# A change to a kernel

A Trainium2 kernel in raw Bass. Each change is traced through the code before it is run; then its result is given, and at the end why.

## The inputs

The reference program's inputs, by name, type and shape:

~~~text
x: float32 [1250, 768]
src: int32 [21250]
dst: int32 [21250]
edge_type_8: int32 [21250]
L0_gnn_W1: float32 [8, 768, 768]
L0_gnn_root1: float32 [768, 768]
L0_gnn_b1: float32 [768]
L0_gnn_W2: float32 [8, 768, 768]
L0_gnn_root2: float32 [768, 768]
L0_gnn_b2: float32 [768]
~~~

## The kernel

This version passes the check below. Parts that the changes do not touch are left out, as marked.

~~~python
import math
from contextlib import ExitStack
import concourse.bass as bass
from concourse import mybir
def rgcn_residual_layernorm(nc, x, src, dst, etype, w_all, b1, b2, out):
    f32, f32r, bf16, i32 = mybir.dt.float32, mybir.dt.float32r, mybir.dt.bfloat16, mybir.dt.int32
    ALU, ACT, AX = mybir.AluOpType, mybir.ActivationFunctionType, mybir.AxisListType
    N, D = x.shape
    E = src.shape[0]
    Q = w_all.shape[0]
    R = Q // 2 - 1
    P = 128
    K = D // P
    HALF = D // 2
    T = -(-N // P)
    ROWS = [min(P, N - t * P) for t in range(T)]
    LOG_P = P.bit_length() - 1
    EP = max(p for p in range(1, P + 1) if E % p == 0)
    EJ = E // EP
    NB = R * T
    SEG = 2 * T
    def bucket_tiles(t):
        mean = ROWS[t] * E / N / R
        return math.ceil((mean + 3 * math.sqrt(mean)) / P)
    BT = bucket_tiles(0)
    BT_LAST = bucket_tiles(T - 1)
    assert all(bucket_tiles(t) == BT for t in range(T - 1)) and BT_LAST <= BT
    RT = BT * (T - 1) + BT_LAST
    MAIN = R * RT
    SPILL = -(-E // P)
    COLS = MAIN + SPILL
    FIRST = [BT * t for t in range(T)]
    END = FIRST[1:] + [RT]
    SLOT = [i % BT for i in range(RT)]
    NSPLIT = BT
    NRAW = 6
    RAW_USES = [len(range(s, RT, NRAW)) for s in range(NRAW)]
    IDX_CUT = (RT + 1) // 2
    STEPS = 2 * T
    BANKS = 4
    CJ = 10
    CHUNKS = EJ // CJ
    ROOT1 = R // 2
    MEAN1 = R
    ROOT2 = R + 1
    MEAN2 = Q - 1
    NEAR = 5
    EPS = 1e-5
    assert T % 2 == 0 and STEPS % BANKS == 0 and EJ % CJ == 0 and CHUNKS <= STEPS and R == 8 and T == 10
    ctx = ExitStack()
    with ctx:
        def sb(name, shape, dt=f32):
            return ctx.enter_context(nc.sbuf_tensor(name, shape, dt))
        def sem(name):
            return ctx.enter_context(nc.semaphore(name))
        y = nc.dram_tensor("y", (R * N, D), f32).ap()
        table = nc.dram_tensor("edge_table", (P * COLS, 2), i32).ap()
# ... lines 58 to 75 left out
        before = sb("before", [P, P], bf16)
# ... lines 77 to 94 left out
        def at(name, shape, dt, offset):
            return nc.alloc_sbuf_tensor_at(name, shape, dt, offset=base + offset * 4)
        A0, G0, X0 = 0, T * D, (T + NRAW + 2 * NSPLIT) * D
        acc = at("acc", [P, T, D], f32, A0)
        raw = at("raw", [P, NRAW, D], f32, G0)
        g_high = at("g_high", [P, NSPLIT, D], f32r, G0 + NRAW * D)
        g_low = at("g_low", [P, NSPLIT, D], f32r, G0 + (NRAW + NSPLIT) * D)
        x_rows = at("x_rows", [P, 2, D], f32, X0)
        is_key = at("is_key", [EP, NB, EJ], bf16, G0)
        assert NB * EJ * 2 <= (NRAW + 2 * NSPLIT) * D * 4
        ranks = at("ranks", [EP, SEG, EJ], f32, A0)
        go_on = at("go_on", [EP, SEG, EJ], bf16, A0 + SEG * EJ)
        EF = A0 + -(-SEG * EJ * 3 // 16) * 8
        edge_f = at("edge_f", [EP, 12, EJ], f32, EF)
        assert EF + 12 * EJ <= T * D
        dst_hot = at("dst_hot", [EP, 2, CJ, P], bf16, X0)
        assert 2 * CJ * P * 2 <= 2 * D * 4
        prod = ctx.enter_context(nc.psum_tensor("prod", [P, BANKS, 512], f32))
        agg = ctx.enter_context(nc.psum_tensor("agg", [P, 2, 2, 512], f32))
        consts_set = sem("consts_set")
        keys_loaded = sem("keys_loaded")
        x_copied = sem("x_copied")
        relu_done = sem("relu_done")
        h_stored = sem("h_stored")
        x_loaded = [sem(f"x_loaded{s}") for s in range(2)]
        bias_loaded = sem("bias_loaded")
        table_cleared = sem("table_cleared")
        dve_step = sem("dve_step")
        pool_step = sem("pool_step")
        rows_counted = sem("rows_counted")
        rows_summed = sem("rows_summed")
        flags_counted = sem("flags_counted")
        flags_summed = sem("flags_summed")
        positions_ready = sem("positions_ready")
        scattered = sem("scattered")
        table_loaded = sem("table_loaded")
        index_loaded = sem("index_loaded")
        hot_ready = sem("hot_ready")
        chunk_counted = sem("chunk_counted")
        transposed = sem("transposed")
        h_high_ready = sem("h_high_ready")
        h_low_ready = sem("h_low_ready")
        w_loaded = sem("w_loaded")
        w_high_ready = sem("w_high_ready")
        w_low_ready = sem("w_low_ready")
        prod_done = sem("prod_done")
        y_staged = sem("y_staged")
        y_stored = [sem(f"y_stored{s}") for s in range(BANKS)]
        root_kept = sem("root_kept")
        raw_loaded = [sem(f"raw_loaded{s}") for s in range(NRAW)]
        high_ready = sem("high_ready")
        low_ready = sem("low_ready")
        one_hot_ready = sem("one_hot_ready")
        tile_used = sem("tile_used")
        bucket_added = sem("bucket_added")
        residual_loaded = [sem(f"residual_loaded{s}") for s in range(2)]
        x_biased = sem("x_biased")
        residual_added = sem("residual_added")
        var_ready = sem("var_ready")
        std_ready = sem("std_ready")
        normed = sem("normed")
        out_stored = sem("out_stored")
        spill_copied = [sem(f"spill_copied{l}") for l in range(2)]
        spill_shifted = [sem(f"spill_shifted{l}") for l in range(2)]
        spill_loaded = [sem(f"spill_loaded{l}") for l in range(2)]
        spill_high = [sem(f"spill_high{l}") for l in range(2)]
        spill_low = [sem(f"spill_low{l}") for l in range(2)]
        spill_hot = [sem(f"spill_hot{l}") for l in range(2)]
        spill_summed = [sem(f"spill_summed{l}") for l in range(2)]
        spill_added = [sem(f"spill_added{l}") for l in range(2)]
        spill_averaged = [sem(f"spill_averaged{l}") for l in range(2)]
        spill_turned = [sem(f"spill_turned{l}") for l in range(2)]
        spill_turned_high = [sem(f"spill_turned_high{l}") for l in range(2)]
        spill_turned_low = [sem(f"spill_turned_low{l}") for l in range(2)]
        spill_multiplied = [sem(f"spill_multiplied{l}") for l in range(2)]
        def unit(q, h):
            return 2 * q + h
        def stored_before(layer, r):
            return layer * (R - 1) + r - 1
        def two_relations(g, r):
            return lambda s: [("sum", g + s // T, r + s // T, s % T)]
        def one_relation(g, r):
            return lambda s: [("sum", g, r, t) for t in range(T) if s == min(2 * t + 3, STEPS - 1)]
        def averaging(g, r, n):
            def actions(s):
                todo = [("sum", g, r, s - 2)] if 2 <= s < T + 2 else []
                for t in ((s - T - 1,) if s < STEPS - 1 else (T - 2, T - 1)):
                    if t >= 0:
                        todo.append(("average", g + 1, 0, t))
                    if t >= 1:
                        todo.append(("turn", n, None, t - 1))
                return todo
            return actions
        def completing(s):
            todo = [("turn", 1, None, T - 1)] if s == 0 else []
            todo.append(("sum", R - 2 + s // T, R - 2 + s // T, s % T))
            return todo + ([("turn", 2, None, s - T - 1)] if s > T else [])
        def last_turn(s):
            return [("turn", 2, None, T - 1)] if s == 0 else []
        def finishing(s):
            if s == 0:
                return [("turn", 3, None, T - 1)]
            return [("sum", 2 * R - 1, R - 1, s - 3)] if 3 <= s < T + 3 else []
        SPILL_STEP = (T - 1, 2)
        def banks(shift, turning=False):
            return lambda s: 2 + s % 2 if turning and s >= T else (s + shift) % BANKS
        block = ctx.enter_context(nc.Block())
        @block.sync
        def _(sp):
            def load_unit(q, h):
                u = unit(q, h)
                if not (isinstance(q, int) and u == 0):
                    sp.wait_ge(w_high_ready, u)
                    sp.wait_ge(w_low_ready, u)
                w = w_all[bass.ds(q, 1), :, h * HALF:(h + 1) * HALF].rearrange("o (k p) n -> p (o k) n", p=P)
                sp.dma_start(w_raw[:], w).then_inc(w_loaded, 16)
            def store_y(yc, r, s):
                h, t = divmod(s, T)
                sp.wait_ge(y_staged, STEPS * yc + s + 1)
                sp.dma_start(y[bass.ds(r * N + t * P, ROWS[t]), h * HALF:(h + 1) * HALF],
                             y_stage[0:ROWS[t], s % BANKS, :]).then_inc(y_stored[s % BANKS], 16)
            def relation(q, yc, r):
                for s in range(STEPS):
                    store_y(yc, r, s)
                    if s == 4:
                        load_unit(q + 1, 0)
                    if s == 14:
                        load_unit(q + 1, 1)
            for n, a in enumerate((dst, etype, src)):
                sp.dma_start(edge_i[:, n, :], a.rearrange("(p j) -> p j", p=EP)).then_inc(keys_loaded, 16)
            load_unit(0, 0)
            for t in range(T):
                if t >= 2:
                    sp.wait_ge(transposed, 2 * (t - 1))
                sp.dma_start(x_rows[0:ROWS[t], t % 2, :],
                             x[t * P:t * P + ROWS[t], :]).then_inc(x_loaded[t % 2], 16)
            load_unit(0, 1)
            for n, b in enumerate((b1, b2)):
                sp.dma_start(bias[:, n, :], b.rearrange("(o n) -> o n", o=1).to_broadcast([P, D]))\
                    .then_inc(bias_loaded, 16)
            sp.wait_ge(consts_set, 1)
            sp.dma_start(table.rearrange("(p c) w -> p (c w)", p=P),
                         edges[:].rearrange("p c w -> p (c w)")).then_inc(table_cleared, 16)
            sp.dma_start(y[0:N, :], x).then_inc(x_copied, 16)
            with sp.Fori(0, ROOT1) as q:
                relation(q, q, q + 1)
            load_unit(ROOT1 + 1, 0)
            sp.wait_ge(scattered, 16 * EJ)
            sp.dma_start(edges[:].rearrange("p c w -> p (c w)"),
                         table.rearrange("(p c) w -> p (c w)", p=P)).then_inc(table_loaded, 16)
            load_unit(ROOT1 + 1, 1)
            with sp.Fori(ROOT1 + 1, R) as q:
                relation(q, q - 1, q)
            load_unit(ROOT2, 0)
            load_unit(ROOT2, 1)
            for t in range(T):
                sp.wait_ge(relu_done, t + 1)
                sp.dma_start(y[t * P:t * P + ROWS[t], :], acc[0:ROWS[t], t, :]).then_inc(h_stored, 16)
            load_unit(ROOT2 + 1, 0)
            load_unit(ROOT2 + 1, 1)
            sp.wait_ge(transposed, 4 * T)
            for t in range(T):
                if t >= 2:
                    sp.wait_ge(residual_added, t - 1)
                sp.dma_start(x_rows[0:ROWS[t], t % 2, :],
                             x[t * P:t * P + ROWS[t], :]).then_inc(residual_loaded[t % 2], 16)
                for s in (2 * t, 2 * t + 1):
                    store_y(R - 1, 1, s)
                    if s == 4:
                        load_unit(ROOT2 + 2, 0)
                    if s == 14:
                        load_unit(ROOT2 + 2, 1)
            with sp.Fori(2, R) as r:
                relation(r + ROOT2, stored_before(1, r), r)
            for t in range(T):
                sp.wait_ge(normed, t + 1)
                sp.dma_start(out[t * P:t * P + ROWS[t], :], acc[0:ROWS[t], t, :]).then_inc(out_stored, 16)
            sp.wait_ge(out_stored, 16 * T)
        @block.gpsimd
        def _(pool):
            steps = [0]
            def link(ins):
                steps[0] += 1
                ins.then_inc(pool_step, 1)
                pool.wait_ge(pool_step, steps[0])
# ... lines 280 to 294 left out
            def low_of_unit(q, h):
                u = unit(q, h)
                pool.wait_ge(w_high_ready, u + 1)
                pool.tensor_tensor(w_low[:, h], w_raw[:], w_high[:, h].bitcast(f32), ALU.subtract)\
                    .then_inc(w_low_ready, 1)
            def wait_both(semaphore, value):
                value = value if isinstance(value, int) else pool.snap(pool.to_reg(value))
                pool.wait_ge(table_loaded, 16)
                pool.wait_ge(semaphore, value)
            def load_index(part, r, count):
                buf, first = ((index_a, 0), (index_b, IDX_CUT))[part]
                n = buf.shape[1]
                pool.tensor_copy(buf[:], edges[:, bass.ds(r * RT + first, n), 0]).then_inc(index_loaded, 1)
                wait_both(index_loaded, count)
            def wait_y(layer, r):
                for s in range(BANKS):
                    pool.wait_ge(y_stored[s], 16 * (STEPS // BANKS) * (stored_before(layer, r) + 1))
            def gather(g, r, i, written, following):
# ... lines 313 to 315 left out
                if i == NRAW + 1:
                    load_index(1, r, 2 * g + 2)
                if i == IDX_CUT + NRAW + 1 and following is not None:
                    load_index(0, following, 2 * g + 3)
                col = index_a[:, i:i + 1] if i < IDX_CUT else index_b[:, i - IDX_CUT:i - IDX_CUT + 1]
                pool.indirect_dma_start(raw[:, slot, :], None, y[0:written * N, :],
                                        bass.IndirectOffsetOnAxis(ap=col, axis=0),
                                        bounds_check=row_limit, oob_is_err=False)\
                    .then_inc(raw_loaded[slot], 16)
            def gather_relation(g, r, following, written=R):
                for i in range(RT):
                    gather(g, r, i, written, following)
            def gather_spilled(layer, g):
                pool.wait_ge(low_ready, NRAW + RT * g)
                n = pool.value_load(spill_n[0:1, 0:1], min_val=0, max_val=SPILL)
                with pool.If(n > 0):
                    wait_y(layer, R - 1)
                    with pool.Fori(0, n) as i:
                        pool.wait_ge(spill_added[layer], NB * i + 1)
                        pool.tensor_copy(spill_index[:], edges[:, bass.ds(i + MAIN, 1), 0])\
                            .then_inc(spill_copied[layer], 1)
                        wait_both(spill_copied[layer], i + 1)
                        pool.indirect_dma_start(raw[:, 0, :], None, y,
                                                bass.IndirectOffsetOnAxis(ap=spill_index[:], axis=0),
                                                bounds_check=row_limit, oob_is_err=False)\
                            .then_inc(spill_loaded[layer], 16)
                    pool.wait_ge(spill_added[layer], NB * n + 1)
                pool.end_ifs()
            for u in range(NEAR):
                low_of_unit(u // 2, u % 2)
            pool.wait_ge(table_cleared, 16)
            pool.wait_ge(positions_ready, 1)
            for j in range(EJ):
                pool.indirect_dma_start(table, bass.IndirectOffsetOnAxis(ap=position[:, j:j + 1], axis=0),
                                        payload[:, j, :], None).then_inc(scattered, 16)
            pool.wait_ge(scattered, 16 * EJ)
            pool.wait_ge(chunk_counted, CHUNKS)
            link(pool.memset(raw[:], 0.0))
            pool.wait_ge(table_loaded, 16)
            load_index(0, 1, 1)
            pool.wait_ge(x_copied, 16)
            wait_y(0, ROOT1)
            with pool.Fori(0, ROOT1) as g:
                gather_relation(g, g + 1, g + 2, ROOT1 + 1)
            wait_y(0, ROOT1 + 1)
            gather_relation(R - 4, R - 3, 0, R - 2)
            gather_relation(R - 3, 0, R - 2, R - 2)
            wait_y(0, R - 2)
            gather_relation(R - 2, R - 2, R - 1, R - 1)
            gather_spilled(0, R - 1)
            wait_y(0, R - 1)
            gather_relation(R - 1, R - 1, 1)
            for t in range(T):
                pool.wait_ge(residual_loaded[t % 2], 16 * (t // 2 + 1))
                pool.wait_ge(bias_loaded, 32)
                pool.tensor_tensor(x_rows[:, t % 2, :], x_rows[:, t % 2, :], bias[:, 1, :], ALU.add)\
                    .then_inc(x_biased, 1)
            with pool.Fori(1, R - 2) as r:
                wait_y(1, r)
                gather_relation(r + R - 1, r, r + 1)
            wait_y(1, R - 2)
            gather_relation(2 * R - 3, R - 2, 0)
            pool.wait_ge(h_stored, 16 * T)
            gather_relation(2 * R - 2, 0, R - 1)
            gather_spilled(1, 2 * R - 1)
            wait_y(1, R - 1)
            gather_relation(2 * R - 1, R - 1, None)
        @block.scalar
        def _(act):
            def high_of_unit(q, h):
                u = unit(q, h)
                act.wait_ge(w_loaded, 16 * (u + 1))
                if not (isinstance(q, int) and q == 0):
                    act.wait_ge(prod_done, T * (u - 1))
                act.activation(w_high[:, h], w_raw[:], ACT.Copy).then_inc(w_high_ready, 1)
            def high_of_tile(g, i):
                slot = i % NRAW
                act.wait_ge(raw_loaded[slot], 16 * (RAW_USES[slot] * g + i // NRAW + 1))
                prev = i - NSPLIT if i >= NSPLIT else max(range(SLOT[i], RT, NSPLIT)) - RT
                act.wait_ge(tile_used, NSPLIT + RT * g + prev + 1)
                act.activation(g_high[:, SLOT[i], :], raw[:, slot, :], ACT.Copy).then_inc(high_ready, 1)
            def bucket(g, t):
                for i in range(FIRST[t], END[t]):
                    high_of_tile(g, i)
            def high_of_turn(n, t):
                for hh in range(2):
                    u = 2 * T * n + 2 * t + hh
                    act.wait_ge(transposed, u + 1)
                    bank = hh if n else u % BANKS
                    act.activation(h_high[:, 3 * hh:3 * hh + 3, t * P:(t + 1) * P],
                                   prod[:, bank, 0:HALF].rearrange("p (k n) -> p k n", n=P), ACT.Copy)\
                        .then_inc(h_high_ready, 1)
            def relu(t):
                act.wait_ge(bucket_added, 2 + T * (R - 1) + t + 1)
                act.wait_ge(root_kept, STEPS + T + t + 1)
                act.activation(acc[:, t, :], acc[:, t, :], ACT.Relu).then_inc(relu_done, 1)
            def stage_y(yc, k, s, bank):
                act.wait_ge(prod_done, k + 1)
                if not (isinstance(yc, int) and yc == 0 and s < BANKS):
                    act.wait_ge(y_stored[s % BANKS], 16 * ((STEPS // BANKS) * yc + s // BANKS))
                act.activation(y_stage[:, s % BANKS, :], prod[:, bank, 0:HALF], ACT.Copy)\
                    .then_inc(y_staged, 1)
            def matrix(q, yc, bank, actions=lambda s: [], more=True, spilled=None):
                for s in range(STEPS):
                    todo = actions(s)
                    sums = [a for a in todo if a[0] != "turn"]
                    for n, (what, a, _, t) in enumerate(sums[:1] + [("stage", 0, 0, 0)] + [a for a in todo if a not in sums[:1]]):
                        if what == "stage":
                            if yc is not None:
                                stage_y(yc, STEPS * q + s, s, bank(s))
                        elif what == "turn":
                            if a == 2:
                                relu(t)
                            high_of_turn(a, t)
                        else:
                            bucket(a, t)
                    if s == 1:
                        high_of_unit(q, 1)
                    if s == 11 and more:
                        high_of_unit(q + 1, 0)
                    if spilled and s == SPILL_STEP[spilled[0]]:
                        high_spilled(*spilled)
            def high_spilled(layer, g):
                act.wait_ge(positions_ready, 1)
                act.wait_ge(tile_used, NSPLIT + RT * g)
                n = act.value_load(spill_n[0:1, 0:1], min_val=0, max_val=SPILL)
                with act.If(n > 0):
                    with act.Fori(0, n) as i:
                        act.wait_ge(spill_loaded[layer], i * 16 + 16)
                        act.activation(g_high[:, 0, :], raw[:, 0, :], ACT.Copy).then_inc(spill_high[layer], 1)
                        for t in range(T):
                            act.wait_ge(spill_turned[layer], i * T + t + 1)
                            act.activation(g_high[:, 1, :].rearrange("p (c n) -> p c n", c=2),
                                           prod[:, 0:2, 0:HALF], ACT.Copy).then_inc(spill_turned_high[layer], 1)
                act.end_ifs()
            high_of_unit(0, 0)
            for t in range(T):
                high_of_turn(0, t)
            matrix(0, 0, banks(0))
            with act.Fori(1, ROOT1) as q:
                matrix(q, q, banks(0))
            high_of_unit(ROOT1, 1)
            high_of_unit(ROOT1 + 1, 0)
            with act.Fori(ROOT1 + 1, R - 1) as q:
                matrix(q, q - 1, banks(0), two_relations(2 * q - 2 * ROOT1 - 2, 0))
            matrix(R - 1, R - 2, banks(0, True), averaging(R - 4, None, 1))
            matrix(MEAN1, None, None, completing, spilled=(0, R - 1))
            matrix(ROOT2, None, None, last_turn)
            matrix(ROOT2 + 1, R - 1, banks(2))
            with act.Fori(2, R - 1) as r:
                matrix(r + ROOT2, stored_before(1, r), banks(2), one_relation(r + R - 2, None))
            matrix(MEAN2 - 1, 2 * R - 3, banks(2, True), averaging(2 * R - 3, None, 3))
            matrix(MEAN2, None, None, finishing, more=False, spilled=(1, 2 * R - 1))
            for t in range(T):
                act.wait_ge(var_ready, t + 1)
                act.activation(std[:, t % 2, 0:1], moments[:, t % 2, 1:2], ACT.Sqrt, bias=eps[:])\
                    .then_inc(std_ready, 1)
        @block.tensor
        def _(pe):
            def transpose_half(read, u, bank):
                for k in range(3):
                    c = 3 * (u % 2) + k
                    mm = pe.transpose(prod[:, bank, k * P:(k + 1) * P], read[:, c * P:(c + 1) * P], identity[:])
                mm.then_inc(transposed, 1)
            def product(q, h, t, bank):
                n = K * 3
                for k in range(K):
                    for left, right in ((h_high, w_high), (h_high, w_low), (h_low, w_high)):
                        n -= 1
                        mm = pe.matmul(prod[:, bank, 0:HALF], left[:, k, t * P:(t + 1) * P], right[:, h, k, :],
                                       start=(k == 0 and left is h_high and right is w_high), stop=(n == 0))
                return mm
            def unit_ready(q, h):
                pe.wait_ge(w_high_ready, unit(q, h) + 1)
                pe.wait_ge(w_low_ready, unit(q, h) + 1)
            def step(q, s, bank, free):
                h, t = divmod(s, T)
                if t == 0:
                    unit_ready(q, h)
                for wait in free:
                    pe.wait_ge(*wait)
                product(q, h, t, bank).then_inc(prod_done, 1)
            def bucket(g, t):
                par = t % 2
                pe.wait_ge(bucket_added, T * g + t + 1)
                pe.wait_ge(one_hot_ready, T * g + t + 1)
                last = END[t] - 1
                for i in range(FIRST[t], END[t]):
                    pe.wait_ge(low_ready, NRAW + RT * g + i + 1)
                    for part in (g_high, g_low):
                        for c in range(2):
                            mm = pe.matmul(agg[:, par, c, 0:HALF], one_hot[:, par, i - FIRST[t], :],
                                           part[:, SLOT[i], c * HALF:(c + 1) * HALF],
                                           start=(i == FIRST[t] and part is g_high),
                                           stop=(i == last and part is g_low), skip_group_check=True)
                    mm.then_inc(tile_used, 1)
            def sum_rows():
                pe.wait_ge(rows_counted, 1)
                pe.matmul(agg[:, 1, 0, 0:NB], before[0:EP, :], small_bf[0:EP, 1, :], start=True, stop=True)\
                    .then_inc(rows_summed, 1)
            def sum_flags():
                pe.wait_ge(flags_counted, 1)
                pe.matmul(agg[:, 1, 0, 0:1], before[0:EP, :], small_bf[0:EP, 2, 0:1], start=True, stop=True)
                pe.matmul(agg[:, 1, 1, 0:1], ones[0:EP, :], small_bf[0:EP, 2, 0:1], start=True, stop=True)\
                    .then_inc(flags_summed, 1)
            def sum_spilled(layer, g):
                kept_steps = STEPS * (1 + 2 * layer) + SPILL_STEP[layer] + 1
                q = (MEAN1, MEAN2)[layer]
                pe.wait_ge(positions_ready, 1)
                pe.wait_ge(bucket_added, 2 + T * g)
                n = pe.value_load(spill_n[0:1, 0:1], min_val=0, max_val=SPILL)
                def sum_bucket(i, key):
                    pe.wait_ge(spill_low[layer], i + 1)
                    pe.wait_ge(spill_hot[layer], i * NB + key + 1)
                    for part in (g_high, g_low):
                        for c in range(2):
                            mm = pe.matmul(agg[:, 0, c, 0:HALF], one_hot[:, 0, 0, :],
                                           part[:, 0, c * HALF:(c + 1) * HALF],
                                           start=part is g_high, stop=part is g_low, skip_group_check=True)
                    mm.then_inc(spill_summed[layer], 1)
                with pe.If(n > 0):
                    pe.wait_ge(root_kept, kept_steps)
                    pe.wait_ge(h_low_ready, 2 * T * (2 + 2 * layer))
                    unit_ready(q, 1)
                    with pe.Fori(0, n) as i:
                        for t in range(T):
                            sum_bucket(i, t)
                            pe.wait_ge(spill_averaged[layer], i * T + t + 1)
                            for c in range(K):
                                mm = pe.transpose(prod[:, c // 3, c % 3 * P:(c % 3 + 1) * P],
                                                  x_rows[:, 0, c * P:(c + 1) * P], identity[:])
                            mm.then_inc(spill_turned[layer], 1)
                            pe.wait_ge(spill_turned_low[layer], i * T + t + 1)
                            for h in range(2):
                                for k in range(K):
                                    cut = slice(k * P, (k + 1) * P)
                                    for left, right in ((g_high, w_high), (g_high, w_low), (g_low, w_high)):
                                        mm = pe.matmul(prod[:, 2 + h, 0:HALF], left[:, 1, cut], right[:, h, k, :],
                                                       start=(k == 0 and left is g_high and right is w_high),
                                                       stop=(k == K - 1 and left is g_low))
                            mm.then_inc(spill_multiplied[layer], 1)
                        with pe.Fori(1, R) as r:
                            for t in range(T):
                                sum_bucket(i, r * T + t)
                pe.end_ifs()
            def turn(n, t):
                if n == 2:
                    pe.wait_ge(relu_done, t + 1)
# ... lines 564 to 567 left out
                for hh in range(2):
                    u = 2 * T * n + 2 * t + hh
                    if t:
                        pe.wait_ge(h_low_ready, u - 1)
                    elif n == 2:
                        pe.wait_ge(root_kept, STEPS + T)
                    else:
                        pe.wait_ge(y_staged, STEPS * (R - 2 if n == 1 else 2 * R - 3) + T)
                    transpose_half(rows, u, hh)
            def staged(yc, turning=False):
                def free(s):
                    if isinstance(yc, int) and yc == 0 and s < BANKS:
                        return []
                    return [(y_staged, STEPS * yc + s + 1 - (2 if turning and s >= T else BANKS))]
                return free
            def kept(base, before, n=None, turning=False):
                def free(s):
                    wait = [(h_low_ready, 2 * T * n + 2 * s + 2)] if n is not None and s < T else []
                    if s < 2 and n is not None:
                        return wait + [(before[0], before[1] - 1 + s)]
                    if s < BANKS:
                        return wait + [(h_low_ready, 2 * T * (n + 1))]
                    return wait + [(root_kept, base + s + 1 - (2 if turning and s >= T else BANKS))]
                return free
            def matrix(q, bank, free, actions=lambda s: [], spilled=None, middle=None):
                for s in range(STEPS):
                    if s == T and middle:
                        middle()
                    step(q, s, bank(s), free(s))
                    for what, a, _, t in actions(s):
                        if what == "turn":
                            turn(a, t)
                        else:
                            bucket(a, t)
                    if spilled and s == SPILL_STEP[spilled[0]]:
                        sum_spilled(*spilled)
            pe.wait_ge(pool_step, 3)
            pe.wait_ge(consts_set, 1)
# ... lines 606 to 613 left out
            pe.wait_ge(h_low_ready, 2 * T)
            matrix(0, banks(0), staged(0), middle=sum_rows)
            matrix(1, banks(0), staged(1), middle=sum_flags)
            with pe.Fori(2, ROOT1) as q:
                matrix(q, banks(0), staged(q))
            for s in range(STEPS):
                step(ROOT1, s, s % BANKS, [(y_staged, STEPS * ROOT1 - BANKS + s + 1) if s < BANKS
# ... lines 621 to 629 left out
            with pe.Fori(ROOT1 + 1, R - 1) as q:
                matrix(q, banks(0), staged(q - 1), two_relations(2 * q - 2 * ROOT1 - 2, 0))
            matrix(R - 1, banks(0, True), staged(R - 2, True), averaging(R - 4, None, 1))
            matrix(MEAN1, banks(2, True), kept(STEPS, (y_staged, STEPS * (R - 1)), 1, True), completing,
                   spilled=(0, R - 1))
            matrix(ROOT2, banks(2), kept(2 * STEPS, (root_kept, 2 * STEPS), 2), last_turn)
            matrix(ROOT2 + 1, banks(2), lambda s: [(root_kept, 3 * STEPS - BANKS + s + 1)] if s < BANKS
                   else staged(R - 1)(s))
            with pe.Fori(2, R - 1) as r:
                matrix(r + ROOT2, banks(2), staged(stored_before(1, r)), one_relation(r + R - 2, None))
            matrix(MEAN2 - 1, banks(2, True), staged(2 * R - 3, True), averaging(2 * R - 3, None, 3))
            matrix(MEAN2, banks(2), kept(3 * STEPS, (y_staged, 2 * STEPS * (R - 1)), 3), finishing,
                   spilled=(1, 2 * R - 1))
        @block.vector
        def _(dve):
            steps = [0]
            def link(ins):
                steps[0] += 1
                ins.then_inc(dve_step, 1)
                dve.wait_ge(dve_step, steps[0])
            def low_of_unit(u, h=None):
                dve.wait_ge(w_high_ready, u + 1)
                if isinstance(u, int) and u == NEAR:
                    dve.wait_ge(w_low_ready, u)
                h = h if h is not None else u % 2
                dve.tensor_tensor(w_low[:, h], w_raw[:], w_high[:, h].bitcast(f32), ALU.subtract)\
                    .then_inc(w_low_ready, 1)
            def low_of_half(u, t, bank):
                k = 3 * (u % 2)
                psum = prod[:, bank, 0:HALF].rearrange("p (k n) -> p k n", n=P)
                high = h_high[:, k:k + 3, t * P:(t + 1) * P].bitcast(f32)
                low = h_low[:, k:k + 3, t * P:(t + 1) * P]
                dve.wait_ge(h_high_ready, u + 1)
                dve.tensor_tensor(low, psum, high, ALU.subtract).then_inc(h_low_ready, 1)
            def keep(k, t, h, bank, plus):
                dve.wait_ge(prod_done, k + 1)
                a = acc[:, t, h * HALF:(h + 1) * HALF]
                if plus is None:
                    ins = dve.tensor_copy(a, prod[:, bank, 0:HALF])
                else:
                    b = a if plus == "acc" else bias[:, 0, h * HALF:(h + 1) * HALF]
                    ins = dve.tensor_tensor(a, prod[:, bank, 0:HALF], b, ALU.add)
                ins.then_inc(root_kept, 1)
            def prepare(g, r, t):
                par = t % 2
                dve.wait_ge(tile_used, NSPLIT + RT * g + (END[t - 2] if t >= 2 else END[T - 2 + t] - RT))
                for i in range(FIRST[t], END[t]):
                    ins = dve.tensor_scalar(one_hot[:, par, i - FIRST[t], :], column[:],
                                            dst_flat[:, bass.ds(r * BT * T + i, 1)], None, ALU.is_equal)
                ins.then_inc(one_hot_ready, 1)
                for i in range(FIRST[t], END[t]):
                    dve.wait_ge(high_ready, RT * g + i + 1)
                    dve.tensor_tensor(g_low[:, SLOT[i], :], raw[:, i % NRAW, :],
                                      g_high[:, SLOT[i], :].bitcast(f32), ALU.subtract).then_inc(low_ready, 1)
            def add(g, r, t):
                dve.wait_ge(tile_used, NSPLIT + RT * g + END[t])
                a = acc[:, t, :].rearrange("p (c n) -> p c n", c=2)
                dve.scalar_tensor_tensor(a, agg[:, t % 2, :, 0:HALF], inv_count[:, bass.ds(r * T + t, 1)], a,
                                         ALU.mult, ALU.add).then_inc(bucket_added, 1)
            def average(g, t):
                n = 1 if g < R else 3
                dve.wait_ge(tile_used, NSPLIT + RT * g + END[t])
                if t >= 2:
                    dve.wait_ge(transposed, 2 * T * n + 2 * (t - 1))
                dve.tensor_scalar(x_rows[:, t % 2, :].rearrange("p (c n) -> p c n", c=2),
                                  agg[:, t % 2, :, 0:HALF], inv_count[:, t:t + 1], None, ALU.mult)\
                    .then_inc(bucket_added, 1)
            def added(g, t):
                dve.wait_ge(bucket_added, 2 + T * g + t + 1)
            def low_of_turn(n, t):
                for hh in range(2):
                    u = 2 * T * n + 2 * t + hh
                    low_of_half(u, t, hh if n else u % BANKS)
            def matrix(q, actions, keep_step=None, more=True, spilled=None, after=None):
                cut = SPILL_STEP[spilled[0]] if spilled else -1
                order = [(s, a[1:]) for s in range(STEPS) for a in actions(s) if a[0] != "turn"]
                ready = n = 0
                for s in range(STEPS):
                    if keep_step:
                        keep_step(s)
                    for what, *a in actions(s):
                        if what == "turn":
                            low_of_turn(a[0], a[2])
                            continue
                        ahead = n + 1 < len(order) and not (s <= cut < order[n + 1][0])
                        for m in range(ready, n + 1 + ahead):
                            prepare(*order[m][1])
                        ready = n + 1 + ahead
                        n += 1
                        if what == "average":
                            average(a[0], a[2])
                        else:
                            if keep_step:
                                dve.wait_ge(root_kept, STEPS * (1 if q == MEAN1 else 3) + (s if q == MEAN1 else a[2]) + 1)
                            add(*a)
                    if s == 2:
                        low_of_unit(unit(q, 1), 1)
                    if s == 12 and more:
                        low_of_unit(unit(q + 1, 0), 0)
                    if s == cut:
                        add_spilled(*spilled)
                    if after:
                        after(s)
            def add_spilled(layer, g):
# ... lines 734 to 737 left out
                def shift_and_sum(i, key):
                    dve.wait_ge(spill_shifted[layer], i * (NB + 1) + key + 1)
                    dve.tensor_scalar(one_hot[:, 0, 0, :], column[:], spill_gid[:], None,
                                      ALU.is_equal).then_inc(spill_hot[layer], 1)
                    dve.wait_ge(spill_hot[layer], i * NB + key + 1)
                    dve.tensor_scalar(spill_gid[:], spill_gid[:], float(-P), None, ALU.add)\
                        .then_inc(spill_shifted[layer], 1)
                    dve.wait_ge(spill_summed[layer], i * NB + key + 1)
                with dve.If(n > 0):
                    dve.wait_ge(root_kept, STEPS * (1 + 2 * layer) + SPILL_STEP[layer] + 1)
                    dve.wait_ge(transposed, 2 * T * (2 + 2 * layer))
                    with dve.Fori(0, n) as i:
# ... lines 750 to 784 left out
            F = [edge_f[:, n, :] for n in range(12)]
            TILE, DL, TYPE, SRC, KEY, ROW, GID, MPOS, CAP, FLAG, RANK, SPOS = F
            INT = [edge_i[:, n, :] for n in range(4)]
# ... lines 788 to 872 left out
            with dve.Fori(ROOT1 + 1, R - 1) as q:
                matrix(q, two_relations(2 * q - 2 * ROOT1 - 2, 2 * q - 2 * ROOT1 - 1))
            matrix(R - 1, averaging(R - 4, R - 3, 1))
            def keep_mean1(s):
                dve.wait_ge(bucket_added, 2 + T * (R - 2) + (s - T + 1 if s >= T else 0))
                keep(STEPS * MEAN1 + s, s % T, s // T, banks(2, True)(s), plus="acc")
            matrix(MEAN1, completing, keep_mean1, spilled=(0, R - 1))
            for s in range(STEPS):
                if s == 0:
                    low_of_turn(2, T - 1)
                    dve.wait_ge(transposed, 6 * T)
                    dve.wait_ge(h_stored, 16 * T)
                keep(STEPS * ROOT2 + s, s % T, s // T, banks(2)(s), plus=None)
                if s == 2:
                    low_of_unit(unit(ROOT2, 1))
# ... lines 888 to 899 left out
            with dve.Fori(2, R - 1) as r:
                matrix(r + ROOT2, one_relation(r + R - 2, r - 1))
            matrix(MEAN2 - 1, averaging(2 * R - 3, R - 2, 3))
            def norm(t):
                dve.wait_ge(std_ready, t + 1)
                link(dve.reciprocal(std[:, t % 2, 1:2], std[:, t % 2, 0:1]))
                dve.tensor_scalar(acc[:, t, :], acc[:, t, :], moments[:, t % 2, 0:1], std[:, t % 2, 1:2],
                                  ALU.subtract, ALU.mult).then_inc(normed, 1)
            def keep_mean2(s):
                dve.wait_ge(bucket_added, 2 + T * (2 * R - 1) + (s - T + 1 if s >= T else 0))
                keep(STEPS * MEAN2 + s, s % T, s // T, banks(2)(s), plus="acc")
            def layer_norm(s):
                t = s - T
                if t >= 0:
                    dve.wait_ge(root_kept, 3 * STEPS + s + 1)
                    dve.bn_stats(stats[:, t % 2, 0, :], acc[:, t, 0:HALF])
                    link(dve.bn_stats(stats[:, t % 2, 1, :], acc[:, t, HALF:D]))
                    dve.bn_aggr(moments[:, t % 2, :], stats[:, t % 2].rearrange("p c s -> p (c s)"))\
                        .then_inc(var_ready, 1)
                if t >= 1:
                    norm(t - 1)
            matrix(MEAN2, finishing, keep_mean2, more=False, spilled=(1, 2 * R - 1), after=layer_norm)
            norm(T - 1)
def kernel(x, src, dst, edge_type_8, L0_gnn_W1, L0_gnn_root1, L0_gnn_b1, L0_gnn_W2, L0_gnn_root2, L0_gnn_b2):
# ... lines 924 to 931 left out
    arrays = {f"in_{k}": np.ascontiguousarray(v) for k, v in arrays.items()}
    nc = bacc.Bacc("TRN2", target_bir_lowering=False, num_devices=1)
    args = [nc.dram_tensor(k, v.shape, mybir.dt.from_np(v.dtype), kind="ExternalInput").ap()
            for k, v in arrays.items()]
    out = nc.dram_tensor("out", x.shape, mybir.dt.float32, kind="ExternalOutput").ap()
    rgcn_residual_layernorm(nc, *args, out)
    r = run_bass_kernel_spmd(nc, [arrays], core_ids=[0])
    return r.results[0]["out"]
~~~

## The check

Each version is built for the chip and then run in the instruction-level simulator with its race detector on. The run must end, and the outputs must be finite and agree with the reference within bounds. A version can fail by a data race, a semaphore race, a deadlock, NaN or inf, wrong values, a read of memory that it has not written, or a refusal by the build. The simulator fills memory that was never written with NaN and refuses most reads of bytes that still belong to an earlier tile. The race detector takes semaphore waits and drains, with what follows from them, as order. Queue order serves between TensorE's matmuls and transposes, except in the row-tile case below; on another engine it does not order a compute instruction's write after an earlier compute instruction's read, whatever the distance. It also counts as data races, when nothing orders them, two engines on one PSUM bank and 32-partition quadrant, reads included; two matmuls from different row tiles of one tiling mode into one bank and quadrant; and two Pool instructions in which different Q7 cores both read or both write the same 16 partitions, the cores being counted from each operand's start partition. A wait on an engine's compute instruction covers its earlier compute instructions. Most reads of SBUF or PSUM bytes last written under another tensor's name are refused, padding included.

## Change 1, to the kernel above

~~~diff
--- before.py
+++ after.py
@@ -177,18 +177,16 @@
             return lambda s: [("sum", g, r, t) for t in range(T) if s == min(2 * t + 3, STEPS - 1)]
         def averaging(g, r, n):
             def actions(s):
-                todo = [("sum", g, r, s - 2)] if 2 <= s < T + 2 else []
-                for t in ((s - T - 1,) if s < STEPS - 1 else (T - 2, T - 1)):
-                    if t >= 0:
-                        todo.append(("average", g + 1, 0, t))
-                    if t >= 1:
-                        todo.append(("turn", n, None, t - 1))
+                todo = [("sum", g, r, t) for t in range(T) if s == 2 + (4 * t + 3) // 5]
+                if s >= T:
+                    todo.append(("average", g + 1, 0, s - T))
+                if s > T:
+                    todo.append(("turn", n, None, s - T - 1))
                 return todo
             return actions
         def completing(s):
-            todo = [("turn", 1, None, T - 1)] if s == 0 else []
-            todo.append(("sum", R - 2 + s // T, R - 2 + s // T, s % T))
-            return todo + ([("turn", 2, None, s - T - 1)] if s > T else [])
+            turn = [("turn", 1, None, T - 1)] if s == 0 else [("turn", 2, None, s - T - 1)] if s > T else []
+            return [("sum", R - 2 + s // T, R - 2 + s // T, s % T)] + turn
         def last_turn(s):
             return [("turn", 2, None, T - 1)] if s == 0 else []
         def finishing(s):
@@ -415,25 +413,36 @@
                     act.wait_ge(y_stored[s % BANKS], 16 * ((STEPS // BANKS) * yc + s // BANKS))
                 act.activation(y_stage[:, s % BANKS, :], prod[:, bank, 0:HALF], ACT.Copy)\
                     .then_inc(y_staged, 1)
-            def matrix(q, yc, bank, actions=lambda s: [], more=True, spilled=None):
+            def matrix(q, yc, bank, actions=lambda s: [], more=True, spilled=None, ahead=False):
+                cut = SPILL_STEP[spilled[0]] if spilled else -1
+                order = [(s, a) for s in range(STEPS) for a in actions(s) if a[0] != "turn"]
+                ready = n = 0
                 for s in range(STEPS):
-                    todo = actions(s)
-                    sums = [a for a in todo if a[0] != "turn"]
-                    for n, (what, a, _, t) in enumerate(sums[:1] + [("stage", 0, 0, 0)] + [a for a in todo if a not in sums[:1]]):
-                        if what == "stage":
-                            if yc is not None:
-                                stage_y(yc, STEPS * q + s, s, bank(s))
-                        elif what == "turn":
-                            if a == 2:
-                                relu(t)
-                            high_of_turn(a, t)
-                        else:
-                            bucket(a, t)
+                    sums = sum(a[0] != "turn" for a in actions(s))
+                    turns = [a for a in actions(s) if a[0] == "turn"]
+                    n += sums
+                    if not ahead:
+                        for m in range(ready, n):
+                            bucket(order[m][1][1], order[m][1][3])
+                        ready = n
+                    if yc is not None:
+                        stage_y(yc, STEPS * q + s, s, bank(s))
+                    for _, turn, _, t in turns:
+                        if turn == 2:
+                            relu(t)
+                    if ahead and sums:
+                        last = min(n + 1, len(order))
+                        last -= last > n and s <= cut < order[n][0]
+                        for m in range(ready, last):
+                            bucket(order[m][1][1], order[m][1][3])
+                        ready = last
+                    for _, turn, _, t in turns:
+                        high_of_turn(turn, t)
                     if s == 1:
                         high_of_unit(q, 1)
                     if s == 11 and more:
                         high_of_unit(q + 1, 0)
-                    if spilled and s == SPILL_STEP[spilled[0]]:
+                    if s == cut:
                         high_spilled(*spilled)
             def high_spilled(layer, g):
                 act.wait_ge(positions_ready, 1)
@@ -458,13 +467,13 @@
             high_of_unit(ROOT1 + 1, 0)
             with act.Fori(ROOT1 + 1, R - 1) as q:
                 matrix(q, q - 1, banks(0), two_relations(2 * q - 2 * ROOT1 - 2, 0))
-            matrix(R - 1, R - 2, banks(0, True), averaging(R - 4, None, 1))
-            matrix(MEAN1, None, None, completing, spilled=(0, R - 1))
+            matrix(R - 1, R - 2, banks(0, True), averaging(R - 4, None, 1), ahead=True)
+            matrix(MEAN1, None, None, completing, spilled=(0, R - 1), ahead=True)
             matrix(ROOT2, None, None, last_turn)
             matrix(ROOT2 + 1, R - 1, banks(2))
             with act.Fori(2, R - 1) as r:
                 matrix(r + ROOT2, stored_before(1, r), banks(2), one_relation(r + R - 2, None))
-            matrix(MEAN2 - 1, 2 * R - 3, banks(2, True), averaging(2 * R - 3, None, 3))
+            matrix(MEAN2 - 1, 2 * R - 3, banks(2, True), averaging(2 * R - 3, None, 3), ahead=True)
             matrix(MEAN2, None, None, finishing, more=False, spilled=(1, 2 * R - 1))
             for t in range(T):
                 act.wait_ge(var_ready, t + 1)
~~~

### Trace

1. Hunks in order.
   - `averaging`: "sum" tiles move to `s == 2 + (4 * t + 3) // 5`; averages to `s - T`; turns to `s - T - 1`. Touches `agg`, `x_rows`, `h_high`, `h_low`, `prod` banks 0 and 1, and the order on PE, ACT and DVE.
   - `completing`: at s = 0 the sum now precedes turn (1, T-1).
   - ACT `matrix`: new `ahead`, `cut`, `order`, `ready`, `n`; order is stage, relu, buckets up to one ahead, turn highs. Without `ahead`: all buckets, then stage, then turns. Touches `g_high`, `high_ready`, `y_staged`, `relu_done`, `h_high_ready`.
   - Call sites: `ahead=True` for R-1, MEAN1 and MEAN2-1.
   - No buffer, shape or semaphore is added.

2. Schedule by hand, T = 10. Sum steps for t = 0..9 are 2, 3, 4, 5, 5, 6, 7, 8, 9, 9: each tile once, in order. Averages 0..9 fall on s = 10..19 and turns 0..8 on s = 11..19. Turn 9 stays in `completing` or `finishing` at s = 0. Counts of `bucket_added` (20 per matrix) and `transposed` are unchanged. PE, ACT and DVE share the functions, so the semaphore numbering still agrees.

3. Is h_high overwritten too early, with turns one step sooner? In matrix R-1, turn t is at step 11 + t. The last product that reads tile t is step 10 + t (h = 1). PE issues that product before the transpose, and the Trainium skill's TensorE page says matmuls start and complete in program order. ACT writes only after `act.wait_ge(transposed, u + 1)`, and DVE writes h_low after `h_high_ready`. For t = 0 the product of step 10 precedes turn 0 at step 11. No overlap.

4. PSUM banks for the turns. Turn 0 uses banks 0 and 1; steps 8 and 9 used them last, and step 10 onward uses 2 and 3. PE waits `y_staged, STEPS * (R - 2) + T`, so steps 0..9 have been read out. Later turns wait `h_low_ready, u - 1`, which covers the DVE read of the same bank from the preceding turn, and that followed the ACT read. MEAN1 step 2 reuses bank 0 only after `h_low_ready` = 40, which includes turn 9. Closed.

5. x_rows slots. Average t writes slot t % 2 after `transposed` >= 2Tn + 2(t-1), meaning turn t-2 is complete. PE does turn t-2 at step T + t - 1, before average t's bucket at T + t. At t = 2: turn 0 is at step 11 and average 2 at step 12. The wait can be met. Lines of PE `turn` are partly left out; the wait on the average probably stands there, and nothing printed alters it.

6. Does `ahead` on ACT deadlock against PE and DVE? First trip, R-1, s = 2: n = 1, last = 2, buckets 0 and 1. Bucket 1's highs wait on `tile_used` of bucket 0, as `prev = i - NSPLIT`. PE runs bucket 0 after product 2, whose `y_staged` wait is for STEPS * yc - 1, already met. Bucket 0 needs `low_ready`, which DVE produces before it waits for bucket 1's highs. No cycle.

7. Double step s = 5. ACT enters with ready = 4, n becomes 5, and last = 6: buckets 4 and 5. DVE's first action prepares tile 4, then `add` 3; its second prepares 5, then `add` 4. PE runs bucket 3 (lows from step 4), then bucket 4, which needs `add` 2 and tile 4's lows. ACT's bucket 5 needs bucket 4 used. Each wait points to work issued earlier. s = 9 with tiles 8 and 9 is alike: DVE prepares average 0 ahead, and ACT has n = 10, last = 11, so it supplies that bucket.

8. Step with average and turn, s = 12. DVE prepares average bucket 3 before `average` 2 and before the lows of turn 1. ACT stages 12, does bucket 3, then `high_of_turn(1, 1)`. Bucket 3 needs PE bucket 2, which PE issues before turn 1. Transposes of turn 1 wait for lows of turn 0, and DVE did those at step 11. Last trip s = 19: n = 20, last = 20, and `order[n]` is not evaluated, since `last > n` is false. No index error.

9. `completing` at s = 0 in MEAN1. PE: product 0 needs turn 0's lows, then bucket (6, 0), then turn 9. DVE: keep 0, prepare 0 and 1, add 0, then the lows of turn 9. ACT: buckets 0 and 1, then the highs of turn 9. Could product 2's wait for 40 lows block something needed for turn 9? Turn 9 sits at PE step 0, and from PE bucket 1's highs need only bucket 0 used. The wait for 40 is met without product 2.

10. Relu before the bucket. At s = 11 ACT's `relu(0)` waits for `bucket_added` 2 + 70 + 1, made by DVE `add` at s = 10, which first waits for the highs of (7, 1). ACT at s = 10 has ready = 10, n = 11, last = 12, so those highs precede the relu. They need PE bucket (7, 0) used; product 10 waits for keep 8. At s = 19 relu(8) needs the highs of tile 9, done at s = 18. Without the look-ahead this order would be circular; the line `last = min(n + 1, len(order))` closes it.

11. Spill boundary, `cut` = 9. At s = 9, n = 10 and `order[10][0]` = 10, so `s <= cut < order[n][0]` takes last back to 10. At s = 8 it compares 9 < 9, false, and bucket 9 goes ahead. DVE's `not (s <= cut < order[n + 1][0])` gives the same cuts. Pool holds back the g = 7 gathers until the spill is done, and ACT does not ask for them earlier. `add_spilled` is partly left out; its position is unaltered. In layer 2 `finishing` has no `ahead`.

12. Matrices without `ahead`. `two_relations` has one bucket before stage, as before. `one_relation` at s = 19 has tiles 8 and 9, and now both precede `stage_y(19)`. Bucket 9 needs PE bucket 8, after product 19, which needs y_staged through step 15 only. Bucket 8's lows come from DVE at s = 17, prepared ahead once ACT reaches s = 19; ACT gets there, as products 18 and 19 do not wait for DVE. `finishing` and `last_turn` keep relu before turn.

13. Stores and weights. SP after store 14 waits for unit (q+1, 0) lows, DVE s = 12. That needs ACT through s = 12, whose stage needs only store 8. ACT stalls for store 14 first at stage 18. `high_of_unit(q + 1, 0)` at s = 11 needs prod_done through step 9. No circle.

14. Weighing: slots, banks and counts kept their guards, and only issue order moved. The riskiest access is ACT's relu ahead of the next bucket; `last = min(n + 1, len(order))` with the matching cut closes it. The residual doubt lies in the left-out lines of `gather` and `turn`. The forecast is a pass.

Verdict before the run: it passes the check (chance of passing: 90 in 100).

### Result

The version passed the check.

## Why change 1 passed

A near version deadlocked:

~~~text
DeadlockException: Deadlock detected!
simulate(): machine quiescent with 18 timeline(s) still parked — deadlock:
  core 0 I-15102: parked on SemWait { wait: SyncWait { sync_type: semaphore, id: 122, ant_name: Some("h_high_ready"), wait_mode: sem_ge_imm, wait_value: Some(39), wait_reg: None }, receive_overhead_ns: 7 }
  core 0 I-1868: parked on SemWait { wait: SyncWait { sync_type: semaphore, id: 141, ant_name: Some("low_ready"), wait_mode: sem_ge_imm, wait_value: Some(181), wait_reg: None }, receive_overhead_ns: 8 }
[cut]
~~~

From that version to this one:

~~~diff
--- before.py
+++ after.py
@@ -186,7 +186,6 @@
             return actions
         def completing(s):
-            todo = [("turn", 1, None, T - 1)] if s == 0 else []
-            todo.append(("sum", R - 2 + s // T, R - 2 + s // T, s % T))
-            return todo + ([("turn", 2, None, s - T - 1)] if s > T else [])
+            turn = [("turn", 1, None, T - 1)] if s == 0 else [("turn", 2, None, s - T - 1)] if s > T else []
+            return [("sum", R - 2 + s // T, R - 2 + s // T, s % T)] + turn
         def last_turn(s):
             return [("turn", 2, None, T - 1)] if s == 0 else []
~~~

The easiest place to break is MEAN1, s = 0. With `ahead=True`, ACT sets n = 1, last = 2, so it issues the highs of buckets (6, 0) and (6, 1) before `high_of_turn(1, 9)`. Bucket 1's highs wait for `tile_used` of bucket 0. DVE and PE follow the list order of `completing`, so the line that holds is `return [("sum", R - 2 + s // T, R - 2 + s // T, s % T)] + turn`. The sum comes first, so DVE makes bucket 0's lows before it waits for the turn's highs.

The near version put the turn first. DVE entered `low_of_turn(1, 9)` with u = 38 and waited for `h_high_ready` 39, the first parked wait in the message. PE stood in bucket (6, 0), where `pe.wait_ge(one_hot_ready, T * g + t + 1)`, here 61, comes before any `low_ready` wait and only DVE's `prepare` of that bucket meets it. The second parked wait, 181, is for that bucket's first low: with RT = 29, `NRAW + RT * g + i + 1` = 6 + 174 + 0 + 1. Since PE parks earlier, that wait is likely Pool's, in the left-out lines of `gather`, before tile 6 reuses raw slot 0. ACT, likely among the parked timelines cut from the message, waited for bucket 0's `tile_used` before it would issue that high: a cycle. The rule comes from the code: each queue runs in order, and once ACT issues the next bucket's highs before a turn's, DVE must make the current bucket's lows before it waits for that turn's highs.

On a chip. No chip run of this version is shown, and a pass in the simulator leaves that open.

The trace in hindsight. The forecast was right. Step 9 decided it: it traced MEAN1 at s = 0 with the sum before the turn on PE, ACT and DVE, the very order the near version lacked, though it did not say that the reverse order is circular. Step 14 ranked the relu order as riskiest instead. One false remark, in step 12: "`finishing` and `last_turn` keep relu before turn". `finishing` issues only turn 3, and `if turn == 2:` gives it no relu; the verdict did not rest on it. The recounted schedule, banks and semaphore values hold. Step 5 guessed at left-out lines of `turn` ("probably stands there"), step 11 relied on the position of `add_spilled`, and step 14 kept doubt over `gather` and `turn`; the pass settles these for the simulator only on the paths that this run took, and nothing shown says that it took the spill's `If(n > 0)`.

To carry over. When one engine's queue is changed to issue the next bucket ahead of a turn, check at each step that has both that the engines it feeds also take the sum before the turn, above all at the first step of a matrix.
